# A change to a kernel

A Trainium2 kernel in raw Bass. Each change is traced through the code before it is run; then its result is given, and at the end why.

## The reference

~~~python
import numpy as np
import jax
import jax.numpy as jnp
def _softmax(x, axis=-1):
    return jax.nn.softmax(x, axis=axis)
def _gelu(x):
    return jax.nn.gelu(x, approximate=True)
def _silu(x):
    return jax.nn.silu(x)
def _sigmoid(x):
    return jax.nn.sigmoid(x)
def _layernorm(x, axis=-1, eps=1e-05):
    m = jnp.mean(x, axis=axis, keepdims=True)
    v = jnp.var(x, axis=axis, keepdims=True)
    return (x - m) / jnp.sqrt(v + eps)
def _scatter_add(tgt, idx, src, axis=0):
    return tgt.at[idx].add(src)
def _segment_sum(src, seg, n):
    return jax.ops.segment_sum(src, seg, n)
kernel_name = 'mk_macaron_d1_jaxref_r4_484ca6'
def setup_inputs(seed: int=0):
    np.random.seed(seed)
    _w = jnp.asarray
    def _L0_attn_setup():
        import jax, jax.numpy as jnp
        import numpy as np
        B, T, D = (4, 512, 256)
        H = 4
        K = D // H
        V = D // H
        M = 64
        GATE_LOGIT_NORMALIZER = 8.0
        NORM_EPS = 1e-05
        def _swish(x):
            return x * jax.nn.sigmoid(x)
        def _gsa_recurrence(q, k, v, s, g, scale):
            b, t, h, dk = q.shape
            dv = v.shape[-1]
            m = s.shape[-1]
            def step(carry, inp):
                hk, hv = carry
                q_t, k_t, v_t, s_t, g_t = inp
                ge = jnp.exp(g_t)
                hk = hk * ge[:, :, None, :] + k_t[..., :, None] * s_t[..., None, :]
                logits = jnp.einsum('bhk,bhkm->bhm', q_t * scale, hk)
                p = jax.nn.softmax(logits, axis=-1)
                hv = hv * ge[..., :, None] + s_t[..., :, None] * v_t[..., None, :]
                o_t = jnp.einsum('bhm,bhmv->bhv', p, hv)
                return ((hk, hv), o_t)
            init = (jnp.zeros((b, h, dk, m), q.dtype), jnp.zeros((b, h, m, dv), q.dtype))
            xs = tuple((jnp.moveaxis(a, 1, 0) for a in (q, k, v, s, g)))
            _, o = jax.lax.scan(step, init, xs)
            return jnp.moveaxis(o, 0, 1)
        key = jax.random.key(seed)
        ks = jax.random.split(key, 6)
        sc = lambda n: 1.0 / np.sqrt(n)
        return {'x': jax.random.normal(ks[0], (B, T, D), jnp.float32), 'Wq': jax.random.normal(ks[1], (D, H * K), jnp.float32) * sc(D), 'Wk': jax.random.normal(ks[2], (D, H * K), jnp.float32) * sc(D), 'Wv': jax.random.normal(ks[3], (D, H * V), jnp.float32) * sc(D), 'Wf': jax.random.normal(ks[4], (D, H * M), jnp.float32) * sc(D), 'g_norm_w': jnp.ones((V,), jnp.float32), 'Wo': jax.random.normal(ks[5], (H * V, D), jnp.float32) * sc(H * V)}
    _L0_attn_in = _L0_attn_setup()
    def _L0_ffn_setup():
        import jax, jax.numpy as jnp
        import numpy as np
        D_MODEL, D_FF, D2, DL = (256, 1024, 64, 64)
        D1 = D_FF // D2
        BATCH, SEQ = (2, 256)
        KERNEL_SCALE = D2 ** 0.5
        key = jax.random.key(seed)
        ks = jax.random.split(key, 7)
        xav = lambda k, shape, fan: jax.random.normal(k, shape, jnp.float32) * (2.0 / sum(fan)) ** 0.5
        x = jax.random.normal(ks[0], (BATCH, SEQ, D_MODEL), jnp.float32)
        m1 = xav(ks[1], (D_MODEL, DL), (D_MODEL, DL))
        m2 = xav(ks[2], (DL, D1, D2), (DL, D_FF))
        mb = jax.random.normal(ks[3], (D1, D2), jnp.float32)
        w1 = xav(ks[4], (D_MODEL, D1, D2), (D_MODEL, D_FF))
        w2 = xav(ks[5], (D2, D1, D_MODEL), (D_FF, D_MODEL)) * KERNEL_SCALE
        b2 = jax.random.normal(ks[6], (D_MODEL,), jnp.float32)
        return {'x': x, 'm1': m1, 'm2': m2, 'mb': mb, 'w1': w1, 'w2': w2, 'b2': b2}
    _L0_ffn_in = _L0_ffn_setup()
    _d = {'L0_attn_x': _L0_attn_in['x'], 'L0_attn_Wq': _L0_attn_in['Wq'], 'L0_attn_Wk': _L0_attn_in['Wk'], 'L0_attn_Wv': _L0_attn_in['Wv'], 'L0_attn_Wf': _L0_attn_in['Wf'], 'L0_attn_g_norm_w': _L0_attn_in['g_norm_w'], 'L0_attn_Wo': _L0_attn_in['Wo'], 'L0_ffn_m1': _L0_ffn_in['m1'], 'L0_ffn_m2': _L0_ffn_in['m2'], 'L0_ffn_mb': _L0_ffn_in['mb'], 'L0_ffn_w1': _L0_ffn_in['w1'], 'L0_ffn_w2': _L0_ffn_in['w2'], 'L0_ffn_b2': _L0_ffn_in['b2']}
    _x0 = _d['L0_attn_x']
    _d['L0_attn_x'] = jax.random.normal(jax.random.fold_in(jax.random.key(seed), 1), (32, 512, 256), dtype=_x0.dtype)
    del _x0
    return _d
def reference(L0_attn_x, L0_attn_Wq, L0_attn_Wk, L0_attn_Wv, L0_attn_Wf, L0_attn_g_norm_w, L0_attn_Wo, L0_ffn_m1, L0_ffn_m2, L0_ffn_mb, L0_ffn_w1, L0_ffn_w2, L0_ffn_b2):
    def _L0_attn_ref(x, Wq, Wk, Wv, Wf, g_norm_w, Wo):
        import jax, jax.numpy as jnp
        import numpy as np
        B, T, D = (4, 512, 256)
        H = 4
        K = D // H
        V = D // H
        M = 64
        GATE_LOGIT_NORMALIZER = 8.0
        NORM_EPS = 1e-05
        def _swish(x):
            return x * jax.nn.sigmoid(x)
        def _gsa_recurrence(q, k, v, s, g, scale):
            b, t, h, dk = q.shape
            dv = v.shape[-1]
            m = s.shape[-1]
            def step(carry, inp):
                hk, hv = carry
                q_t, k_t, v_t, s_t, g_t = inp
                ge = jnp.exp(g_t)
                hk = hk * ge[:, :, None, :] + k_t[..., :, None] * s_t[..., None, :]
                logits = jnp.einsum('bhk,bhkm->bhm', q_t * scale, hk)
                p = jax.nn.softmax(logits, axis=-1)
                hv = hv * ge[..., :, None] + s_t[..., :, None] * v_t[..., None, :]
                o_t = jnp.einsum('bhm,bhmv->bhv', p, hv)
                return ((hk, hv), o_t)
            init = (jnp.zeros((b, h, dk, m), q.dtype), jnp.zeros((b, h, m, dv), q.dtype))
            xs = tuple((jnp.moveaxis(a, 1, 0) for a in (q, k, v, s, g)))
            _, o = jax.lax.scan(step, init, xs)
            return jnp.moveaxis(o, 0, 1)
        b, t, d = x.shape
        q = _swish((x @ Wq).reshape(b, t, H, K))
        k = _swish((x @ Wk).reshape(b, t, H, K))
        v = (x @ Wv).reshape(b, t, H, V)
        f = jax.nn.log_sigmoid((x @ Wf).reshape(b, t, H, M)) / GATE_LOGIT_NORMALIZER
        s = 1.0 - jnp.exp(f)
        o = _gsa_recurrence(q, k, v, s, f, scale=K ** (-0.5))
        o = o * jax.lax.rsqrt(jnp.mean(o * o, axis=-1, keepdims=True) + NORM_EPS) * g_norm_w
        return o.reshape(b, t, H * V) @ Wo
    def _L0_ffn_ref(x, m1, m2, mb, w1, w2, b2):
        import jax, jax.numpy as jnp
        import numpy as np
        D_MODEL, D_FF, D2, DL = (256, 1024, 64, 64)
        D1 = D_FF // D2
        BATCH, SEQ = (2, 256)
        KERNEL_SCALE = D2 ** 0.5
        x_shape = x.shape
        xf = x.reshape(-1, x_shape[-1])
        d1 = w1.shape[1]
        lr = xf @ m1
        mask_logits = jnp.einsum('bl,lxy->bxy', lr, m2) + mb
        quant_mask = jnp.argmax(mask_logits, axis=-1)
        w1p = jnp.transpose(w1, (1, 2, 0))
        w2p = jnp.transpose(w2, (1, 0, 2))
        j = jnp.arange(d1)[None, :]
        w = w1p[j, quant_mask]
        mid = jnp.einsum('ai,aji->aj', xf, w)
        relu = jax.nn.relu(mid)
        v = w2p[j, quant_mask]
        res = jnp.einsum('ai,aij->aj', relu, v) + b2
        return res.reshape(x_shape)
    x = L0_attn_x
    x = x + 0.5 * _L0_ffn_ref(_layernorm(x, axis=-1), L0_ffn_m1, L0_ffn_m2, L0_ffn_mb, L0_ffn_w1, L0_ffn_w2, L0_ffn_b2)
    x = x + _L0_attn_ref(_layernorm(x, axis=-1), L0_attn_Wq, L0_attn_Wk, L0_attn_Wv, L0_attn_Wf, L0_attn_g_norm_w, L0_attn_Wo)
    x = x + 0.5 * _L0_ffn_ref(_layernorm(x, axis=-1), L0_ffn_m1, L0_ffn_m2, L0_ffn_mb, L0_ffn_w1, L0_ffn_w2, L0_ffn_b2)
    return x
_drawn_inputs = setup_inputs
def setup_inputs(seed=0):
    import zlib
    import numpy as np
    out = dict(_drawn_inputs(seed))
    spreads = {'L0_attn_g_norm_w': (1.0, 0.2)}
    factors = {'L0_attn_Wq': 8.0, 'L0_attn_Wk': 8.0}
    for name, (base, spread) in spreads.items():
        noise = np.random.default_rng([zlib.crc32(name.encode()), seed]).standard_normal(out[name].shape)
        drawn = base * np.exp(spread * noise) if base else spread * noise
        out[name] = jnp.asarray(drawn.astype(out[name].dtype))
    for name, factor in factors.items():
        out[name] = (out[name] * factor).astype(out[name].dtype)
    return out
~~~

## The kernel

This version passes the check below. Parts that the changes do not touch are left out, as marked.

~~~python
from contextlib import ExitStack
import concourse.bass as bass
from concourse import mybir
P = 128
class Tile:
    def __init__(self, n0, base, tiles, i=None, unroll=2):
        self.n = n0 if i is None else i * unroll + n0
        self.row = self.n - base
        self.slot = n0 % 2
        self.half = n0 // 2 if i is None else i * (unroll // 2) + n0 // 2
        self.ring = n0 % 4
        self.chunk = (n0 - base) % 4
        self.quarter = n0 // 4 if i is None else i * (unroll // 4) + n0 // 4
        self.seq = (n0 - base) // 4 if i is None else i * (unroll // 4) + (n0 - base) // 4
        self.last = base + tiles
    def has(self, lag):
        return not isinstance(self.n, int) or 0 <= self.n - lag < self.last
def after(eng, sem, tile, lag=0):
    if tile.has(lag):
        eng.wait_ge(sem, tile.n + (1 - lag))
def after_dma(eng, sems, tile, lag=0):
    if tile.has(lag):
        eng.wait_ge(sems[tile.slot], tile.half * 16 + 16 * (1 - lag // 2))
def after_ring_dma(eng, sems, tile, lag=0):
    if tile.has(lag):
        back, ring = divmod(tile.ring - lag, 4)
        eng.wait_ge(sems[ring], tile.quarter * 16 + 16 * (1 + back))
class Phase:
    def __init__(self, stages, tiles, base, unroll, longest_lag, starts_at, opening=None, closing=None):
        self.stages = [(*entry, 0)[:3] for entry in stages]
        self.tiles, self.base, self.unroll, self.starts_at = tiles, base, unroll, starts_at
        self.opening, self.closing = opening, closing
        low = min(o for _, o, _ in self.stages)
        high = max(o for _, o, _ in self.stages)
        self.first, self.end = -high, tiles - low
        self.loop_from = -(-(longest_lag - low) // unroll) * unroll
        self.trips = (tiles - high - self.loop_from) // unroll
        self.loop_to = self.loop_from + self.trips * unroll
    def step(self, s, i=None):
        if s == self.first and self.opening:
            self.opening()
        for stage, offset, extra in self.stages:
            if i is not None or 0 <= s + offset < self.tiles + extra:
                stage(Tile(self.base + s + offset, self.base, self.tiles, i, self.unroll))
        if s == self.end - 1 and self.closing:
            self.closing()
# ... lines 47 to 58 left out
def build(nc, a, out, tiles, d_model, d_ff, d2, d_low, heads):
    f32, f16, bf16 = mybir.dt.float32, mybir.dt.float16, mybir.dt.bfloat16
# ... lines 61 to 75 left out
    HD = d_model // heads
    PAIRS = d_model // P
    CHUNKS = 4
    GATE = 1.0 / 8.0
    QK_SCALE = float(HD) ** -0.5
    MIDDLE = P // 2
    ctx = ExitStack()
    with ctx:
        def sb(name, shape, dt=f32):
            return ctx.enter_context(nc.sbuf_tensor(name, shape, dt))
        def sem(name):
            return ctx.enter_context(nc.semaphore(name))
        def pair(name):
            return [sem(f"{name}0"), sem(f"{name}1")]
        def four(name):
            return [sem(f"{name}{r}") for r in range(4)]
# ... lines 92 to 103 left out
        eps_col = sb("eps_col", [P, 1])
        eps_sum_col = sb("eps_sum_col", [P, 1])
        ident32 = sb("ident32", [P, P])
# ... lines 107 to 114 stand in the diff
        x_res = sb("x_res", [P, 2, d_model])
        x_out = sb("x_out", [P, 2, d_model])
        step = sb("step", [P, GROUPS, d2 + 2], bf16)
        low_h1 = sb("low_h1", [P, 2, P], f16)
        low_hl = sb("low_hl", [P, 2, P], f16)
        runmax = sb("runmax", [P, d_ff])
# ... lines 121 to 126 stand in the diff
        loaded = {n: sem(f"loaded_{n}") for n in names + ["b2", "wqkfv", "wo", "g"]}
        mb_rows_placed = sem("mb_rows_placed")
# ... lines 129 to 154 left out
            def stats(self, dve, t, made=None):
                after(dve, self.centred, t, lag=2)
                after(dve, self.var_eps_made, t, lag=2)
                if made is None:
                    after_dma(dve, self.loaded, t)
                else:
                    after(dve, made, t)
                nc.vector.bn_stats(self.stats_sb[:, t.slot], self.x[:, t.slot]).then_inc(self.stats_made, 1)
# ... lines 163 to 166 left out
            def centre(self, pool, t):
                after(pool, self.moments_made, t)
                nc.gpsimd.tensor_tensor(self.var_eps[:, t.slot], self.moments[:, t.slot, 1:2], eps_col[:, 0:1],
                                        ALU.add).then_inc(self.var_eps_made, 1)
                after(pool, self.var_eps_made, t)
                after(pool, self.low_made, t, lag=2)
                nc.gpsimd.tensor_tensor(self.rstd[:, t.slot], self.var_eps[:, t.slot], minus_half[:, 0:1],
                                        ALU.pow).then_inc(self.rstd_made, 1)
                nc.gpsimd.tensor_tensor(self.xc[:, t.slot], self.x[:, t.slot],
                                        self.moments[:, t.slot, 0:1].broadcast_to([P, d_model]), ALU.subtract
                                        ).then_inc(self.centred, 1)
# ... lines 178 to 188 left out
            def turn(self, sp, t, read):
                if isinstance(t.n, int):
                    after(sp, self.low_made, t)
                    after(sp, read, t, lag=4)
                sp.dma_start_transpose(self.xT_hl[:, t.ring].rearrange("p n k t -> p (n k) t"),
                                       self.xn_hl[:, t.slot].rearrange("p n d -> p (n d)")
                                       ).then_inc(self.xT_turned[t.ring], 16)
        norm = Norm("ffn", x_in)
        norm2 = Norm("att", x_out)
        with ExitStack() as staging:
# ... lines 199 to 255 left out
            def make_attention_consts(pool):
# ... lines 257 to 266 left out
                nc.gpsimd.memset(half_f[:, :], 1.0).then_inc(masks_zeroed, 1)
                pool.wait_ge(masks_zeroed, 3)
                nc.gpsimd.affine_select(out=half_f[:, :], in_=half_f[:, :], compare_op=ALU.is_ge,
# ... lines 270 to 277 stand in the diff
                nc.gpsimd.tensor_scalar(ramp16[:, :], tri_f[:, :], GATE, None, ALU.mult).then_inc(masks_made, 1)
                nc.gpsimd.memset(own_head[:, :], 0.0).then_inc(masks_zeroed, 1)
                pool.wait_ge(masks_zeroed, 4)
                for h in range(P // HD):
                    nc.gpsimd.memset(own_head[h * HD:(h + 1) * HD, h * HD:(h + 1) * HD], 1.0
# ... lines 283 to 289 stand in the diff
                nc.scalar.activation(m2_high2[:, :], m2_f[:, :], ACT.Copy, scale=S_LOW).then_inc(highs_made, 1)
            def round_up(act):
                act.wait_ge(loaded["w1"], 16)
                nc.scalar.activation(w1_hl[:, 0], w1_f[:, :, :], ACT.Copy, scale=S_UP).then_inc(highs_made, 1)
            def round_down(act):
                act.wait_ge(loaded["w2"], 32)
                nc.scalar.activation(w2_hl[:, 0], w2_f[:, :, :], ACT.Copy, scale=S_DOWN).then_inc(highs_made, 1)
                act.wait_ge(loaded["b2"], 16)
                nc.scalar.activation(half_b2[:, :], b2_f[:, :], ACT.Copy, scale=0.5).then_inc(highs_made, 1)
            def round_attention(act):
                act.wait_ge(loaded["wqkfv"], 64)
                nc.scalar.activation(wqkfv_hl[:, 0], wqkfv_f[:, :, :, :].rearrange("p k n d -> p k (n d)"),
                                     ACT.Copy, scale=S_ATT).then_inc(highs_made, 1)
                act.wait_ge(wo_scaled, 1)
                nc.scalar.activation(wo_hl[:, 0], wo_f[:, :, :], ACT.Copy, scale=S_ATT).then_inc(highs_made, 1)
# ... lines 305 to 357 left out
        def first_only(prepare, eng):
            def stage(t):
                if isinstance(t.n, int) and t.n == 0:
                    prepare(eng)
            return stage
        def ffn_phase(src, dst, base, starts_at, low_ps, res_ps, projected=None):
# ... lines 364 to 366 left out
            D = d_model
# ... lines 368 to 373 left out
            def on_sync(sp):
                def load_residual(t):
                    after(sp, out_made, t, lag=2)
                    sp.dma_start(x_res[:, t.slot], src_t[t.row]).then_inc(res_loaded[t.slot], 16)
                def store(t):
                    after(sp, out_made, t)
                    sp.dma_start(dst_t[t.row], x_out[:, t.slot]).then_inc(out_stored[t.slot], 16)
# ... lines 381 to 387 stand in the diff
                    else:
                        for s in range(2):
                            sp.wait_ge(att_stored[s], 16 * 16)
                def finish_stores():
# ... lines 392 to 404 stand in the diff
                return Phase(stages, tiles, base, UNROLL, LONGEST_LAG, starts_at, begin, finish_stores)
            def on_gpsimd(pool):
                def add_bias(t):
                    if is_first(t):
                        pool.wait_ge(highs_made, 5)
                    after_dma(pool, res_loaded, t)
# ... lines 411 to 418 stand in the diff
            def on_scalar(act):
# ... lines 420 to 424 left out
                def low_high(t):
                    after(act, low_done, t)
                    after(act, logits_done, t, lag=2)
# ... lines 428 to 453 stand in the diff
            def on_vector(dve):
                groups = runmax[:, :].rearrange("p (g d) -> p g d", g=GROUPS)
                def first_max(t):
# ... lines 457 to 460 left out
                    nc.vector.tensor_tensor_scan(runmax[:, :], restart[:, :], logits_ps[:, :], FLOOR,
                                                 ALU.add, ALU.max).then_inc(runmax_made, 1)
# ... lines 463 to 474 left out
                def mid_low(t):
                    after(dve, mid_high_made, t)
                    nc.vector.scalar_tensor_tensor(midT_hl[:, t.slot, 1], mid_ps[t.slot], 0.0,
                                                   midT_hl[:, t.slot, 0], ALU.max,
                                                   ALU.subtract).then_inc(mid_low_made, 1)
                def low_low(t):
                    after(dve, low_high_made, t)
                    nc.vector.tensor_tensor(low_hl[d_low:P, t.slot], low_ps[d_low:P, :],
                                            low_hl[d_low:P, t.slot], ALU.subtract).then_inc(low_low_made, 1)
                def finish(t):
# ... lines 485 to 489 left out
                    nc.vector.scalar_tensor_tensor(x_out[:, t.slot],
                                                   res_ps, FFN_SCALE,
                                                   x_res[:, t.slot], ALU.mult, ALU.add).then_inc(out_made, 1)
                def low_of_x1(t):
# ... lines 494 to 501 stand in the diff
                              (lambda t: norm.low(dve, t), 4), (first_only(rest_of_low_rank_out, dve), 4),
                              (first_only(rest_of_up, dve), 3), (mid_low, 0), (low_low, 2), (first_max, 1),
# ... lines 504 to 507 left out
                stages = [(finish, -2), (lambda t: norm.stats(dve, t), 5), (low_low, 2), (first_max, 1),
# ... lines 509 to 511 left out
            def on_tensor(pe):
# ... lines 513 to 606 left out
                if in_first:
                    stages = [(up, 0), (pick, 0), (project_vf, -5), (low_rank, 2), (mask_logits, 1),
                              (project_qk, -5), (down, -1)]
                else:
                    stages = [(mask_logits, 1), (low_rank, 2), (up, 0), (pick, 0), (down, -1)]
                return Phase(stages, tiles, base, UNROLL, LONGEST_LAG, starts_at)
            return on_sync, on_gpsimd, on_scalar, on_vector, on_tensor
        def attention_phase(src, projected, dst, starts_at):
# ... lines 615 to 617 left out
            D = d_model
            fb = sb
            bank_G, bank_T, bank_state, bank_pair = bank(0), bank(1), bank(2), bank(3, 2)
            bank_logits, bank_PtT, bank_o = bank(5), bank(6), bank(7)
            L_ps, col_ps = bank_logits[:, 0:D], bank_logits[:, D:D + PAIRS]
            o_ps, out_ps = bank_o[:, 0:D], bank_o[:, D:2 * D]
            PtT_ps = bank_PtT[:, 0:D]
# ... lines 625 to 636 stand in the diff
            decay_own = fb("decay_own", [P, 4, D])
            decay_col = fb("decay_col", [P, 4, PAIRS])
            St = fb("St", [P, 4, D])
# ... lines 640 to 653 left out
            o_sum_eps = fb("o_sum_eps", [P, 2, heads])
            o_rms = fb("o_rms", [P, 2, heads])
# ... lines 656 to 662 stand in the diff
                return ap.rearrange("p (h m) -> p h m", h=heads)
            def pairs_of(ap):
# ... lines 665 to 667 left out
            LATER = range(1, CHUNKS)
            EARLIER = range(0, CHUNKS - 1)
            def after_chunk(eng, sem, t, counted, lag=0):
                chunk = (t.chunk - lag) % CHUNKS
                if chunk in counted and t.has(lag):
                    seq = t.seq + (t.chunk - lag) // CHUNKS
                    eng.wait_ge(sem, seq * len(counted) + chunk - counted[0] + 1)
            def after_last_chunk(eng, sem, t, counted, lag):
                if (t.chunk - lag) % CHUNKS not in counted:
# ... lines 677 to 688 stand in the diff
                def store(t):
                    after(sp, S["att_res_added"], t)
                    sp.dma_start(dst_t[t.row], x_out[:, t.slot]).then_inc(att_stored[t.slot], 16)
                def turn_o(t):
                    if isinstance(t.n, int):
                        after(sp, S["o_low_made"], t)
                    sp.dma_start_transpose(oT[:, t.slot].rearrange("p n k t -> p (n k) t"),
                                           o_hl[:, t.slot].rearrange("p n d -> p (n d)")
                                           ).then_inc(oT_turned[t.ring], 16)
# ... lines 698 to 714 stand in the diff
                    if t.chunk:
                        after_chunk(pool, S["decay_rows_made"], t, LATER)
                        after_chunk(pool, S["Hk_made"], t, LATER, lag=4)
                        nc.gpsimd.tensor_tensor(
                            pairs_of(decay_own[:, t.ring]), pairs_of(decay_rows[:, t.ring]),
                            own_head[:, :].rearrange("p (a c) -> p a c", a=1).broadcast_to([P, PAIRS, P]),
                            ALU.mult).then_inc(S["decay_own_made"], 1)
                def weight(t):
                    after(pool, S["prob_made"], t)
                    after(pool, S["PtT_done"], t, lag=2)
                    nc.gpsimd.tensor_tensor(Pt[:, t.slot], prob[:, t.slot], expG[:, t.ring],
                                            ALU.mult).then_inc(S["Pt_made"], 1)
                def rms(t):
                    after(pool, S["o_sum_made"], t)
                    nc.gpsimd.tensor_tensor(o_sum_eps[:, t.slot], o_sum[:, t.slot],
                                            eps_sum_col[:, :].broadcast_to([P, heads]),
                                            ALU.add).then_inc(S["o_sum_eps_made"], 1)
# ... lines 732 to 734 left out
                                            ALU.pow).then_inc(S["o_rms_made"], 1)
                    after(pool, S["o_rms_made"], t)
# ... lines 737 to 766 stand in the diff
                    nc.scalar.activation(expnG[:, t.slot], G_ps, ACT.Exp, scale=-1.0
                                         ).then_inc(S["expnG_made"], 1)
                    after(act, S["Pt_made"], t, lag=4)
                    nc.scalar.activation(expG[:, t.ring], G_ps, ACT.Exp).then_inc(S["expG_made"], 1)
# ... lines 771 to 778 left out
                def evacuate_T(t):
# ... lines 780 to 784 left out
                def softmax_exp(t):
# ... lines 786 to 788 left out
                    for h in range(heads):
                        cols = slice(h * HD, (h + 1) * HD)
                        last = nc.scalar.activation(prob[:, t.slot, cols], logit[:, t.slot, cols], ACT.Exp,
                                                    bias=minus_top[:, t.slot, h:h + 1],
                                                    accum_out=total[:, t.slot, h:h + 1])
                    last.then_inc(S["prob_made"], 1)
                def evacuate_PtT(t):
                    after(act, S["PtT_done"], t)
                    after(act, S["o_done"], t, lag=2)
                    nc.scalar.activation(PtT[:, t.slot], pairs_of(PtT_ps), ACT.Copy).then_inc(S["PtT_made"], 1)
                def square(t):
# ... lines 800 to 803 left out
                def o_high(t):
                    after(act, S["o_norm_made"], t)
# ... lines 806 to 827 stand in the diff
                    if isinstance(t.n, int) and t.n == 0:
# ... lines 829 to 897 left out
                def o_low(t):
                    after(dve, S["o_high_made"], t)
                    nc.vector.tensor_tensor(o_hl[:, t.slot, 1], o_norm[:, t.slot], o_hl[:, t.slot, 0],
                                            ALU.subtract).then_inc(S["o_low_made"], 1)
                def finish(t):
                    after(dve, S["proj_done"], t)
                    after_dma(dve, res_loaded, t)
                    after_dma(dve, att_stored, t, lag=2)
                    nc.vector.scalar_tensor_tensor(x_out[:, t.slot], out_ps, HD ** 0.5 / S_ATT,
# ... lines 907 to 913 stand in the diff
                def is_first(t):
                    return isinstance(t.n, int) and t.n == 0
                def transpose_kSt(t):
# ... lines 917 to 921 left out
                    for n, rows in enumerate((qkv[:, t.ring, 1], St[:, t.ring])):
                        for a in range(PAIRS):
                            at = (n * PAIRS + a) * P
                            last = nc.tensor.transpose(bank_T[:, at:at + P], rows[:, a * P:(a + 1) * P],
                                                       ident32[:, :])
                    last.then_inc(S["T_done"], 1)
                def head_products(which, left, right, done):
                    for z in range(2):
                        rows = slice(z * HD, (z + 1) * HD)
# ... lines 931 to 973 left out
                def update_states(t):
                    if t.chunk < CHUNKS - 1:
                        after_last_chunk(pe, S["state_sum_made"], t, EARLIER, lag=1)
                        k, v = qkv[:, t.ring, 1], qkv[:, t.ring, 2]
                        for n, (left, right) in enumerate(((k, St[:, t.ring]), (St[:, t.ring], v))):
                            for a in range(PAIRS):
                                cols = slice(a * P, (a + 1) * P)
                                at = (n * PAIRS + a) * P
                                last = nc.tensor.matmul(bank_state[:, at:at + P], left[:, cols], right[:, cols],
                                                        start=True, stop=True)
                        last.then_inc(S["update_done"], 1)
                def log_gate_sums(t):
# ... lines 986 to 1016 stand in the diff
                        pe.wait_ge(highs_made, 7)
# ... lines 1018 to 1023 left out
                def transpose_Pt(t):
                    after(pe, S["Pt_made"], t)
                    after(pe, S["PtT_made"], t, lag=1)
                    for a in range(PAIRS):
                        last = nc.tensor.transpose(PtT_ps[:, a * P:(a + 1) * P], Pt[:, t.slot, a * P:(a + 1) * P],
                                                   ident32[:, :])
                    last.then_inc(S["PtT_done"], 1)
# ... lines 1031 to 1034 left out
            return on_sync, on_gpsimd, on_scalar, on_vector, on_tensor
        res_loaded, out_stored, att_stored = pair("res_loaded"), pair("out_stored"), pair("att_stored")
# ... lines 1037 to 1044 stand in the diff
            "inv_total_made", "Pt_made", "PtT_done", "PtT_made",
            "update_done", "state_sum_made", "Hk_made", "Hv_made",
# ... lines 1047 to 1052 left out
        unpicked_made, mid_picked = sem("unpicked_made"), sem("mid_picked")
        mid_high_made, mid_low_made = sem("mid_high_made"), sem("mid_low_made")
# ... lines 1055 to 1064 stand in the diff
        sync_3, gpsimd_3, scalar_3, vector_3, tensor_3 = ffn_phase(
            x2, out, tiles, SECOND_AT, bank(0)[:, 0:P], bank(7)[:, 0:d_model])
# ... lines 1067 to 1101 left out
    tokens, d_model = arrays["in_L0_attn_x"].shape
# ... lines 1103 to 1108 left out
~~~

## The check

Each version is built for the chip and then run in the instruction-level simulator with its race detector on. The run must end, and the outputs must be finite and agree with the reference within bounds. A version can fail by a data race, a semaphore race, a deadlock, NaN or inf, wrong values, a read of memory that it has not written, or a refusal by the build. The simulator fills memory that was never written with NaN and refuses most reads of bytes that still belong to an earlier tile.

## Change 1, to the kernel above

~~~diff
--- before.py
+++ after.py
@@ -107,8 +107,7 @@
         wqkfv_hl = sb("wqkfv_hl", [P, 2, KD, 4 * d_model], f16)
         wo_hl = sb("wo_hl", [P, 2, KD, d_model], f16)
         ramp16 = sb("ramp16", [P, P], f16)
-        late16 = sb("late16", [P, P], f16)
-        early16 = sb("early16", [P, P], f16)
+        ones16 = sb("ones16", [P, P], f16)
         causal = sb("causal", [P, P])
         own_head = sb("own_head", [P, P])
         x_in = sb("x_in", [P, 2, d_model])
@@ -121,6 +120,10 @@
         unpicked = sb("unpicked", [P, 2, d_ff], bf16)
         midT_hl = sb("midT_hl", [P, 2, 2, KF, P], f16)
         qkvf_out = sb("qkvf_out", [P, 2, 4, d_model])
+        absgate = sb("absgate", [P, 2, d_model])
+        lnone = sb("lnone", [P, 2, d_model])
+        logsig = sb("logsig", [P, 2, d_model])
+        gates_out = sb("gates_out", [P, 2, 2, d_model])
         att_x_res = sb("att_x_res", [P, 2, d_model])
         att_x_out = sb("att_x_out", [P, 2, d_model])
         names = ["w1", "w2", "m1", "m2", "mb"]
@@ -270,8 +273,7 @@
                                         fill=0.0, base=MIDDLE - 1, pattern=[[0, P]],
                                         channel_multiplier=-1).then_inc(masks_made, 1)
                 pool.wait_ge(masks_made, 3)
-                nc.gpsimd.tensor_scalar(early16[:, :], half_f[:, :], GATE, None, ALU.mult)
-                nc.gpsimd.tensor_scalar(late16[:, :], half_f[:, :], -GATE, GATE, ALU.mult, ALU.add)
+                nc.gpsimd.memset(ones16[:, :], GATE)
                 nc.gpsimd.tensor_tensor(tri_f[:, :], causal[:, :], half_f[:, :],
                                         ALU.subtract).then_inc(masks_made, 1)
                 pool.wait_ge(masks_made, 4)
@@ -283,7 +285,7 @@
                                      ).then_inc(masks_made, 1)
                 pool.wait_ge(masks_made, MASKS)
             def round_low_rank(act):
-                nc.scalar.preload_act_table_set("silu_and_others")
+                nc.scalar.preload_act_table_set("natural_log_exp_and_others")
                 act.wait_ge(loaded["m1"], 32)
                 nc.scalar.activation(m1_hl[:, 0], m1_f[:, :, :], ACT.Copy, scale=S_LOW).then_inc(highs_made, 1)
                 act.wait_ge(loaded["m2"], 32)
@@ -381,7 +383,10 @@
                 def store_projected(t):
                     after(sp, vf_scaled, t)
                     after(sp, swish_made, t)
-                    sp.dma_start(projected[t.row], qkvf_out[:, t.slot]).then_inc(qkvf_stored[t.slot], 16)
+                    sp.dma_start(projected[t.row], qkvf_out[:, t.slot, 0:3]).then_inc(qkvf_stored[t.slot], 16)
+                def store_gates(t):
+                    after(sp, S["gate_low"], t)
+                    sp.dma_start(gates_by_tile[t.row], gates_out[:, t.slot]).then_inc(gates_stored[t.slot], 16)
                 def begin():
                     if in_first:
                         load_low_rank_in(sp)
@@ -392,13 +397,15 @@
                     for s in range(2):
                         if in_first:
                             sp.wait_ge(qkvf_stored[s], 16 * tiles // 2)
+                            sp.wait_ge(gates_stored[s], 16 * tiles // 2)
                         sp.wait_ge(out_stored[s], 16 * (base + tiles) // 2)
                 if in_first:
                     stages = [(lambda t: norm.load(sp, t, src_t), 6), (first_only(load_up, sp), 5),
                               (load_residual, 0), (store, -2),
                               (lambda t: norm.turn(sp, t, mid_picked), 3), (first_only(load_down, sp), 3),
                               (first_only(load_attention, sp), 2),
-                              (lambda t: norm2.turn(sp, t, qk_projected), -4), (store_projected, -6)]
+                              (lambda t: norm2.turn(sp, t, qk_projected), -4), (store_projected, -6),
+                              (store_gates, -8)]
                 else:
                     stages = [(lambda t: norm.load(sp, t, src_t), 6), (load_residual, 0), (store, -2),
                               (lambda t: norm.turn(sp, t, mid_picked), 3)]
@@ -411,8 +418,14 @@
                     nc.gpsimd.tensor_tensor(x_res[:, t.slot], x_res[:, t.slot], half_b2[:, :],
                                             ALU.add).then_inc(res_biased, 1)
                 stages = [(add_bias, -1), (lambda t: norm.centre(pool, t), 5)]
+                def gate_low(t):
+                    after(pool, S["gate_high"], t)
+                    high_low = halves_of(gates_out[:, t.slot])
+                    nc.gpsimd.tensor_tensor(high_low[:, 1], logsig[:, t.slot], high_low[:, 0], ALU.subtract
+                                            ).then_inc(S["gate_low"], 1)
                 if in_first:
-                    stages += [(lambda t: norm2.centre(pool, t), -2), (first_only(make_attention_consts, pool), 0)]
+                    stages += [(lambda t: norm2.centre(pool, t), -2), (gate_low, -7),
+                               (first_only(make_attention_consts, pool), 0)]
                     return Phase(stages, tiles, base, UNROLL, LONGEST_LAG, starts_at,
                                  lambda: make_ffn_consts(pool))
                 return Phase(stages, tiles, base, UNROLL, LONGEST_LAG, starts_at)
@@ -428,26 +441,41 @@
                     nc.scalar.activation(low_hl[:, t.slot], low_ps, ACT.Copy).then_inc(low_high_made, 1)
                     nc.scalar.activation(low_h1[0:d_low, t.slot], low_ps[0:d_low, :],
                                          ACT.Copy).then_inc(low_h1_made, 1)
-                def is_late(t, rows):
-                    return isinstance(t.n, int) and t.row >= tiles - rows
                 def swish(t):
-                    if is_late(t, ROWS_BESIDE_ATTENTION - 1):
-                        nc.scalar.preload_act_table_set("silu_and_others")
+                    nc.scalar.preload_act_table_set("silu_and_others")
                     after(act, qk_projected, t)
                     nc.scalar.activation(qkvf_out[:, t.slot, 0:2], qkvf_ps[:, :].rearrange("p (n d) -> p n d", n=2),
                                          ACT.Silu, scale=1.0 / S_ATT).then_inc(swish_made, 1)
-                    if is_late(t, ROWS_BESIDE_ATTENTION):
-                        nc.scalar.preload_act_table_set("natural_log_exp_and_others")
+                    nc.scalar.preload_act_table_set("natural_log_exp_and_others")
+                def gate_softplus(t):
+                    after(act, vf_scaled, t)
+                    nc.scalar.activation(absgate[:, t.slot], qkvf_out[:, t.slot, 3], ACT.Abs
+                                         ).then_inc(S["gate_abs"], 1)
+                    after(act, S["gate_abs"], t)
+                    nc.scalar.activation(absgate[:, t.slot], absgate[:, t.slot], ACT.Exp, scale=-1.0
+                                         ).then_inc(S["gate_exp"], 1)
+                    after(act, S["gate_exp"], t)
+                    after(act, S["gate_logsig"], t, lag=2)
+                    nc.scalar.activation(lnone[:, t.slot], absgate[:, t.slot], ACT.Ln, bias=1.0
+                                         ).then_inc(S["gate_ln"], 1)
+                def gate_high(t):
+                    after(act, S["gate_logsig"], t)
+                    after_dma(act, gates_stored, t, lag=2)
+                    nc.scalar.activation(gates_out[:, t.slot, 1], logsig[:, t.slot], ACT.Exp, scale=GATE)
+                    nc.scalar.activation(halves_of(gates_out[:, t.slot])[:, 0], logsig[:, t.slot], ACT.Copy
+                                         ).then_inc(S["gate_high"], 1)
                 def scale_vf(t):
                     after(act, vf_projected, t)
                     after_dma(act, qkvf_stored, t, lag=2)
+                    after(act, S["gate_logsig"], t, lag=2)
                     nc.scalar.activation(qkvf_out[:, t.slot, 2:4], qkvf_ps[:, :].rearrange("p (n d) -> p n d", n=2),
                                          ACT.Copy, scale=1.0 / S_ATT).then_inc(vf_scaled, 1)
                 high = (lambda t: norm.high(act, t), 4)
                 if in_first:
                     stages = [high, (first_only(round_up, act), 3), (lambda t: norm2.high(act, t), -3),
                               (mid_high, 0), (scale_vf, -5), (low_high, 2), (first_only(round_down, act), 2),
-                              (swish, -5), (first_only(round_attention, act), -1)]
+                              (swish, -5), (gate_softplus, -5), (gate_high, -6),
+                              (first_only(round_attention, act), -1)]
                     return Phase(stages, tiles, base, UNROLL, LONGEST_LAG, starts_at,
                                  lambda: round_low_rank(act))
                 return Phase([high, (low_high, 2), (mid_high, 0)], tiles, base, UNROLL, LONGEST_LAG, starts_at)
@@ -494,8 +522,13 @@
                     after(dve, norm.stats_made, t, lag=-8)
                     after(dve, norm2.stats_made, t, lag=-1)
                     norm2.low(dve, t)
+                def gate_logsig(t):
+                    after(dve, S["gate_ln"], t)
+                    after(dve, S["gate_low"], t, lag=2)
+                    nc.vector.scalar_tensor_tensor(logsig[:, t.slot], qkvf_out[:, t.slot, 3], 0.0, lnone[:, t.slot],
+                                                   ALU.min, ALU.subtract).then_inc(S["gate_logsig"], 1)
                 if in_first:
-                    stages = [(finish, -2), (lambda t: norm.stats(dve, t), 5),
+                    stages = [(finish, -2), (gate_logsig, -6), (lambda t: norm.stats(dve, t), 5),
                               (lambda t: norm2.stats(dve, t, out_made), -2), (low_of_x1, -3),
                               (lambda t: norm.aggregate(dve, t), 5), (lambda t: norm2.aggregate(dve, t), -2),
                               (first_only(rest_of_low_rank_in, dve), 5), (first_only(first_parts_of_bias, dve), 5),
@@ -625,12 +658,8 @@
             G_ps, decay_ps = bank_G[:, 0:D], bank_G[:, D:2 * D]
             pair_ps = bank_pair[:, :].rearrange("p (z b c) -> p z b c", z=2, b=2)
             qkv = fb("qkv", [P, 4, 3, D])
-            gate = fb("gate", [P, 4, D])
-            absgate = fb("absgate", [P, 2, D])
-            lnone = fb("lnone", [P, 2, D])
-            logsig = fb("logsig", [P, 2, D])
-            gate_hl = fb("gate_hl", [P, 4, 2, D], f16)
-            keep = fb("keep", [P, 4, D])
+            gates = fb("gates", [P, 4, 2, D])
+            mixed = fb("mixed", [P, 4, 1, D])
             expG = fb("expG", [P, 4, D])
             expnG = fb("expnG", [P, 2, D])
             decay_rows = fb("decay_rows", [P, 4, D])
@@ -656,7 +685,8 @@
             o_norm = fb("o_norm", [P, 2, D])
             o_hl = fb("o_hl", [P, 2, 2, D], f16)
             oT = fb("oT", [P, 2, 2, KD, P], f16)
-            gate_loaded, qkv_loaded = four("gate_loaded"), four("qkv_loaded")
+            gates_loaded, mixed_loaded, qkv_loaded = four("gates_loaded"), four("mixed_loaded"), four("qkv_loaded")
+            mixed_rows = gates_d[MIDDLE:tiles * P - MIDDLE].rearrange("(t p) n d -> t p n d", p=P)
             res_loaded, x_res, x_out = pair("att_res_loaded"), att_x_res, att_x_out
             oT_turned = four("oT_turned")
             def heads_of(ap):
@@ -677,12 +707,17 @@
                     lag += 1
                 after_chunk(eng, sem, t, counted, lag)
             def on_sync(sp):
-                def load_gate(t):
-                    after(sp, S["gate_logsig"], t, lag=4)
-                    sp.dma_start(gate[:, t.ring], projected[t.row, :, 3]).then_inc(gate_loaded[t.ring], 16)
+                def load_gates(t):
+                    after(sp, S["St_made"], t, lag=4)
+                    sp.dma_start(gates[:, t.ring], gates_by_tile[t.row]).then_inc(gates_loaded[t.ring], 16)
+                def load_mixed(t):
+                    if t.chunk:
+                        after_chunk(sp, S["decay_col_done"], t, LATER, lag=4)
+                        sp.dma_start(mixed[:, t.ring], mixed_rows[t.row - 1, :, 0:1]
+                                     ).then_inc(mixed_loaded[t.ring], 16)
                 def load_qkv(t):
                     after(sp, S["o_done"], t, lag=4)
-                    sp.dma_start(qkv[:, t.ring], projected[t.row, :, 0:3]).then_inc(qkv_loaded[t.ring], 16)
+                    sp.dma_start(qkv[:, t.ring], projected[t.row]).then_inc(qkv_loaded[t.ring], 16)
                 def load_residual(t):
                     after(sp, S["att_res_added"], t, lag=2)
                     sp.dma_start(x_res[:, t.slot], src_t[t.row]).then_inc(res_loaded[t.slot], 16)
@@ -698,17 +733,15 @@
                 def begin():
                     for s in range(2):
                         sp.wait_ge(qkvf_stored[s], 16 * 16)
+                        sp.wait_ge(gates_stored[s], 16 * 16)
                         sp.wait_ge(out_stored[s], 16 * 16)
                 def finish_stores():
                     for s in range(2):
                         sp.wait_ge(att_stored[s], 16 * tiles // 2)
-                return Phase([(load_residual, -4), (load_qkv, 2), (load_gate, 6), (store, -5), (turn_o, -3)],
+                return Phase([(load_residual, -4), (load_qkv, 2), (load_gates, 4), (load_mixed, 4), (store, -5),
+                              (turn_o, -3)],
                              tiles, base, UNROLL, LONGEST_LAG, starts_at, begin, finish_stores)
             def on_gpsimd(pool):
-                def gate_low(t):
-                    after(pool, S["gate_high"], t)
-                    nc.gpsimd.tensor_tensor(gate_hl[:, t.ring, 1], logsig[:, t.slot], gate_hl[:, t.ring, 0],
-                                            ALU.subtract).then_inc(S["gate_low"], 1)
                 def is_first(t):
                     return isinstance(t.n, int) and t.n == 0
                 def own_decay(t):
@@ -737,30 +770,9 @@
                     after(pool, S["o_low_made"], t, lag=2)
                     nc.gpsimd.tensor_tensor(heads_of(o_norm[:, t.slot]), heads_of(o_raw[:, t.slot]),
                                             per_head(o_rms[:, t.slot]), ALU.mult).then_inc(S["o_norm_made"], 1)
-                return Phase([(rms, -2), (weight, 0), (gate_low, 4), (own_decay, 2)],
+                return Phase([(rms, -2), (weight, 0), (own_decay, 2)],
                              tiles, base, UNROLL, LONGEST_LAG, starts_at)
             def on_scalar(act):
-                def gate_abs(t):
-                    after_ring_dma(act, gate_loaded, t)
-                    nc.scalar.activation(absgate[:, t.slot], gate[:, t.ring], ACT.Abs
-                                         ).then_inc(S["gate_abs"], 1)
-                def gate_softplus(t):
-                    after(act, S["gate_abs"], t)
-                    nc.scalar.activation(absgate[:, t.slot], absgate[:, t.slot], ACT.Exp, scale=-1.0
-                                         ).then_inc(S["gate_exp"], 1)
-                    after(act, S["gate_exp"], t)
-                    after(act, S["gate_logsig"], t, lag=2)
-                    nc.scalar.activation(lnone[:, t.slot], absgate[:, t.slot], ACT.Ln, bias=1.0
-                                         ).then_inc(S["gate_ln"], 1)
-                def gate_high(t):
-                    after(act, S["gate_logsig"], t)
-                    after(act, S["G_done"], t, lag=3)
-                    after_chunk(act, S["decay_col_done"], t, LATER, lag=3)
-                    nc.scalar.activation(gate_hl[:, t.ring, 0], logsig[:, t.slot], ACT.Copy
-                                         ).then_inc(S["gate_high"], 1)
-                    after(act, S["St_made"], t, lag=4)
-                    nc.scalar.activation(keep[:, t.ring], logsig[:, t.slot], ACT.Exp, scale=GATE
-                                         ).then_inc(S["keep_made"], 1)
                 def exp_sums(t):
                     after(act, S["G_done"], t)
                     after(act, S["St_made"], t, lag=2)
@@ -806,22 +818,15 @@
                     after_ring_dma(act, oT_turned, t, lag=2)
                     nc.scalar.activation(o_hl[:, t.slot, 0], o_norm[:, t.slot], ACT.Copy
                                          ).then_inc(S["o_high_made"], 1)
-                return Phase([(evacuate_PtT, -1), (evacuate_T, 1), (square, -2), (gate_abs, 4),
-                               (gate_softplus, 4), (softmax_exp, 0), (o_high, -2),
-                               (gate_high, 4), (exp_sums, 2)],
+                return Phase([(evacuate_PtT, -1), (evacuate_T, 1), (square, -2),
+                               (softmax_exp, 0), (o_high, -2), (exp_sums, 2)],
                              tiles, base, UNROLL, LONGEST_LAG, starts_at)
             def on_vector(dve):
-                def gate_logsig(t):
-                    after(dve, S["gate_ln"], t)
-                    after(dve, S["gate_low"], t, lag=2)
-                    after(dve, S["keep_made"], t, lag=2)
-                    nc.vector.scalar_tensor_tensor(logsig[:, t.slot], gate[:, t.ring], 0.0, lnone[:, t.slot],
-                                                   ALU.min, ALU.subtract).then_inc(S["gate_logsig"], 1)
                 def make_St(t):
                     after(dve, S["expnG_made"], t)
-                    after(dve, S["keep_made"], t)
+                    after_ring_dma(dve, gates_loaded, t)
                     after(dve, S["o_done"], t, lag=4)
-                    nc.vector.scalar_tensor_tensor(St[:, t.ring], keep[:, t.ring], 1.0, expnG[:, t.slot],
+                    nc.vector.scalar_tensor_tensor(St[:, t.ring], gates[:, t.ring, 1], 1.0, expnG[:, t.slot],
                                                    ALU.subtract, ALU.mult, reverse0=True
                                                    ).then_inc(S["St_made"], 1)
                 def mask_AB(t):
@@ -907,7 +912,7 @@
                                                    x_res[:, t.slot], ALU.mult, ALU.add
                                                    ).then_inc(S["att_res_added"], 1)
                 return Phase([(divide_o, -2), (decay_Hv, 0), (sum_squares, -2), (scale_logits, 0),
-                               (gate_logsig, 4), (mask_AB, 1, 2), (finish, -5), (add_states, 0), (decay_Hk, 1), (o_low, -2),
+                               (mask_AB, 1, 2), (finish, -5), (add_states, 0), (decay_Hk, 1), (o_low, -2),
                                (invert_totals, 0), (make_St, 2)],
                              tiles, base, UNROLL, LONGEST_LAG, starts_at)
             def on_tensor(pe):
@@ -986,31 +991,28 @@
                     if is_first(t):
                         pe.wait_ge(masks_made, MASKS)
                         pe.wait_ge(out_made, tiles)
-                    after(pe, S["gate_low"], t)
+                    after_ring_dma(pe, gates_loaded, t)
                     after(pe, S["expG_made"], t, lag=1)
                     after_last_chunk(pe, S["decay_rows_made"], t, LATER, lag=1)
-                    now = gate_hl[:, t.ring]
-                    past = gate_hl[:, (t.ring - 1) % 4]
+                    now = halves_of(gates[:, t.ring])
                     for part in range(2):
                         last = nc.tensor.matmul(G_ps, ramp16[:, :], now[:, part],
                                                 start=(part == 0), stop=(part == 1))
                     if t.chunk:
-                        terms = [(late16, past), (early16, now)]
-                        for n, (ones, gates) in enumerate(terms):
-                            for part in range(2):
-                                last = nc.tensor.matmul(decay_ps, ones[:, :], gates[:, part],
-                                                        start=(n == 0 and part == 0), stop=(n == 1 and part == 1))
+                        after_ring_dma(pe, mixed_loaded, t)
+                        between = halves_of(mixed[:, t.ring])
+                        for part in range(2):
+                            last = nc.tensor.matmul(decay_ps, ones16[:, :], between[:, part],
+                                                    start=(part == 0), stop=(part == 1))
                     last.then_inc(S["G_done"], 1)
                     if t.chunk:
                         after(pe, S["logit_made"], t, lag=2)
                         after_last_chunk(pe, S["decay_col_made"], t, LATER, lag=1)
                         for a in range(PAIRS):
-                            for n, (ones, gates) in enumerate(terms):
-                                for part in range(2):
-                                    last = nc.tensor.matmul(col_ps[:, a:a + 1],
-                                                            gates[:, part, a * P:(a + 1) * P], ones[:, 0:1],
-                                                            start=(n == 0 and part == 0),
-                                                            stop=(n == 1 and part == 1))
+                            for part in range(2):
+                                last = nc.tensor.matmul(col_ps[:, a:a + 1],
+                                                        between[:, part, a * P:(a + 1) * P], ones16[:, 0:1],
+                                                        start=(part == 0), stop=(part == 1))
                         last.then_inc(S["decay_col_done"], 1)
                 def project_out(t):
                     if is_first(t):
@@ -1037,8 +1039,11 @@
         qk_projected, vf_projected = sem("qk_projected"), sem("vf_projected")
         swish_made, vf_scaled = sem("swish_made"), sem("vf_scaled")
         qkvf_stored, qkvf_ps = pair("qkvf_stored"), bank(7)
+        gates_stored = pair("gates_stored")
+        def halves_of(gates):
+            return gates[:, 0].bitcast(f16).rearrange("p (n d) -> p n d", n=2)
         S = {n: sem(n) for n in (
-            "gate_abs", "gate_exp", "gate_ln", "gate_logsig", "gate_high", "gate_low", "keep_made",
+            "gate_abs", "gate_exp", "gate_ln", "gate_logsig", "gate_high", "gate_low",
             "G_done", "expG_made", "expnG_made", "decay_rows_made", "decay_own_made",
             "decay_col_done", "decay_col_made", "St_made", "T_done", "T_made",
             "A_done", "B_done", "AB_masked", "L_done", "logit_made", "minus_top_made", "prob_made",
@@ -1055,10 +1060,11 @@
         res_done, res_biased, out_made = sem("res_done"), sem("res_biased"), sem("out_made")
         x1 = nc.dram_tensor("x1", [tiles * P, d_model], f32, kind="Internal").ap()
         x2 = nc.dram_tensor("x2", [tiles * P, d_model], f32, kind="Internal").ap()
-        projected = nc.dram_tensor("projected", [tiles, P, 4, d_model], f32, kind="Internal").ap()
+        projected = nc.dram_tensor("projected", [tiles, P, 3, d_model], f32, kind="Internal").ap()
+        gates_d = nc.dram_tensor("gates_d", [tiles * P, 2, d_model], f32, kind="Internal").ap()
+        gates_by_tile = gates_d.rearrange("(t p) n d -> t p n d", p=P)
         ATTENTION_AT = tiles + 3
         SECOND_AT = ATTENTION_AT + tiles + 3
-        ROWS_BESIDE_ATTENTION = tiles + 5 - (ATTENTION_AT - 4)
         sync_1, gpsimd_1, scalar_1, vector_1, tensor_1 = ffn_phase(
             a["x"], x1, 0, 0, bank(0)[:, d_model:d_model + P], bank(0)[:, 0:d_model], projected)
         sync_2, gpsimd_2, scalar_2, vector_2, tensor_2 = attention_phase(x1, projected, x2, ATTENTION_AT)
~~~

### Trace

1. Hunks in order.
 - `late16`, `early16` become `ones16` (f16).
 - `absgate`, `lnone`, `logsig`, `gates_out` are allocated early, two slots each.
 - The mask code becomes `memset(ones16, GATE)`. The opening table set becomes natural_log_exp.
 - SP, first phase: `store_projected` sends columns 0:3; `store_gates` (-8) is new; closing waits on `gates_stored`.
 - Pool: `gate_low` (-7). ACT: table loads per `swish`, `gate_softplus` (-5), `gate_high` (-6), one more wait in `scale_vf`. DVE: `gate_logsig` (-6).
 - Attention: rings `gates`, `mixed`; semaphores `gates_loaded`, `mixed_loaded`; `load_gates` and `load_mixed` (4). Gate stages and `keep_made` go. `make_St` and `log_gate_sums` read the new rings.
 - `gates_stored`, `halves_of`, `gates_d` are made; `projected` shrinks to three columns.

2. Names. `S`, `halves_of`, `gates_stored` and `gates_by_tile` belong to `build` and are assigned before the phase calls. The loop variable `gates` in `log_gate_sums` is gone, so the name means the ring there. Closed.

3. `ones16`. Does PE read it unordered? The memset has no increment; later Pool instructions raise `masks_made`, and PE waits for `MASKS`. The removed lines carried no increment either, so the count stands. The Trainium skill's GPSIMD page warns that cores run ahead between consecutive Pool instructions, but completion of an instruction needs all eight cores, and each core takes its shares in order, so the later increment covers the memset. No Pool instruction reads `ones16`.

4. Mathematics of `mixed`. `half_f` is 1 for p ≤ 63. The old sum took the last 64 rows of the past tile and the first 64 of this one, each times 1/8. `gates_d[64:16320]` has 127×128 rows; index row-1 starts at 64+128(row-1), exactly those rows. At row 127 the index is 126, the last. 0.125 is exact in f16. Chunk 0 loads none and reads none.

5. Bit layout. `gates_out[:, slot, 0]` is 1024 bytes; the bitcast gives 512 f16 as two halves of 256. ACT writes half 0, Pool half 1, ACT `Exp` fills column 1, so the whole store source is written. Could the pair look like an f32 NaN? An all-ones f32 exponent needs an f16 exponent of 31, so finite halves never do.

6. First-phase buffers, tile t.
 - `absgate`: Abs, then Exp in place, then Ln, each behind a self-wait. Before Abs(t), `scale_vf(t)` has waited for `gate_logsig(t-2)`, so Ln(t-2) is finished.
 - `lnone`: Ln waits for `gate_logsig` lag 2.
 - `qkvf_out[...,3]`: DVE reads after `gate_ln`; `scale_vf` of t+2 waits for that read and for `qkvf_stored`.
 - `logsig`: DVE overwrites after `gate_low(t-2)`. Pool had waited for `gate_high`, raised by the second of two in-order ACT reads, so both are covered.
 - `gates_out`: `after_dma(act, gates_stored, t, lag=2)` gives half·16: t=2 waits 16, t=127 waits 63·16. Pool's half follows `gate_high`.
 - `gates_stored[slot]`: store t+2 follows that wait, so one DMA per semaphore is in flight.

7. Deadlock in a middle step s. SP waits for `gate_low(s-8)`: Pool step s-1, then ACT step s-2, DVE step s-2, ACT step s-3, PE step s-3, whose transpose is SP step s-4. ACT `gate_high(s-6)` needs DVE's second stage of step s, which needs `gate_ln` from ACT step s-1 and `gate_low(s-8)` from Pool step s-1. `scale_vf(s-5)` needs `gate_logsig(s-7)` from DVE step s-1. The edges traced here point backwards or to an earlier stage, and ACT's wait on `gates_stored` is for SP's last stage of step s, which needs no more than DVE's first stage of step s and earlier steps, so no cycle.

8. Transposes in the loop carry no waits. Is their cover lost? SP `store` waits for `out_made(s-2)`, DVE step s, and DVE wrote `low(s+3)` and `low_of_x1(s-4)` in step s-1. In attention, SP `store` waits for `att_res_added(s-5)`, DVE step s, after `o_low(s-3)` in step s-1. The covers do not use the removed gate wait.

9. Tables. `swish` loads the silu set, then restores natural_log_exp, before Abs, Exp and Ln. The ScalarE page says a missing function gives wrong values silently; here every Exp and Ln, including attention's from step 129 beside the tail, runs after the restoration in queue order. The visible Copy calls use filler functions present in every set.

10. Phase overlap. Attention's SP now opens at step 127 (131-4) and waits 16·16 per slot, so tiles 0..31 are stored. By step 135 `load_gates` reaches tile 8; the closing then waits 1024 per slot. Does the closing hang? It needs `gate_low(127)`, Pool step 134, from ACT step 133. That ACT step needs attention gates of tile 4, loaded at SP step 131. All earlier than 135. The first phase's tail ends at 136 (SP), 135 (Pool), 134 (ACT, DVE); attention loops start no earlier than 131 plus lag 4 plus the stage depth, 137 or later, given that lags of 4 appear and bound the unseen `LONGEST_LAG`.

11. Ring `gates`. Readers are `G_ps` matmuls and `make_St`. `load_gates` waits `St_made` lag 4; St waits for `expnG_made`, which waits for `G_done`. Both readers finish. The column matmuls no longer read this ring, nor the past tile. The old gate waits on `G_done` and `decay_col_done` guarded only removed buffers.

12. Ring `mixed`. `after_chunk(..., LATER, lag=4)` for chunk 1, sequence q waits (q-1)·3+1, the same chunk one sequence back; `decay_col_done` follows the `G_done` matmuls on PE, so all reads are finished. `mixed_loaded[1..3]` gain 16 per sequence, and `quarter*16+16` asks that, given a base of 0, which the fresh semaphores of this phase imply.

13. PE flags. `decay_ps` shares bank 0 with `G_ps`, whose group is complete before the next start, and each `col_ps` column is one closed group. The waits on `expG_made`, `decay_rows_made`, `logit_made` and `decay_col_made` remain, so the banks stay guarded.

14. Side effects of removed waits. ACT's `exp_sums` loses `gate_logsig(s+4)`; the remaining waits include `Pt_made` and `St_made`, and `softmax_exp` before it reads DVE products of tile s. The decay evacuation lines are left out, so their own waits cannot be read.

15. Space. Attention buffers are made after `staging` closes and may reuse its bytes; the opening waits on stores of tile 31 come long after constants were rounded. Early tensors grow by 9,984 bytes, attention shrinks by 6,144; the total cannot be formed. Five semaphores net are added.

16. Weighing. No fault was found. The riskiest new access is the load of `gates` over bytes PE and DVE still read, closed by `after(sp, S["St_made"], t, lag=4)`; next is `mixed`, closed by the `decay_col_done` wait. Residual doubt lies in left-out decay and bank-7 lines and in unformed space totals. The forecast is a pass.

Verdict before the run: it passes the check (chance of passing: 80 in 100).

### Result

The version passed the check. It also gave the right result on a Trainium2 chip.

## Why change 1 passed

A near version produced NaN or inf:

~~~text
NonfiniteError: gates_out has 959 nan elements, 0.731658935546875%
~~~

From that version to this one (the hunks that bear on the fault; 6 others are left out):

~~~diff
--- before.py
+++ after.py
@@ -124,5 +124,5 @@
         lnone = sb("lnone", [P, 2, d_model])
         logsig = sb("logsig", [P, 2, d_model])
-        gates_out = sb("gates_out", [P, 2, 4, d_model], f16)
+        gates_out = sb("gates_out", [P, 2, 2, d_model])
         att_x_res = sb("att_x_res", [P, 2, d_model])
         att_x_out = sb("att_x_out", [P, 2, d_model])
@@ -461,6 +462,6 @@
                     after(act, S["gate_logsig"], t)
                     after_dma(act, gates_stored, t, lag=2)
-                    nc.scalar.activation(keep_of(gates_out[:, t.slot]), logsig[:, t.slot], ACT.Exp, scale=GATE)
-                    nc.scalar.activation(gates_out[:, t.slot, 0], logsig[:, t.slot], ACT.Copy
+                    nc.scalar.activation(gates_out[:, t.slot, 1], logsig[:, t.slot], ACT.Exp, scale=GATE)
+                    nc.scalar.activation(halves_of(gates_out[:, t.slot])[:, 0], logsig[:, t.slot], ACT.Copy
                                          ).then_inc(S["gate_high"], 1)
                 def scale_vf(t):
@@ -1038,6 +1041,6 @@
         qkvf_stored, qkvf_ps = pair("qkvf_stored"), bank(7)
         gates_stored = pair("gates_stored")
-        def keep_of(gates):
-            return gates[:, 2:4].rearrange("p n d -> p (n d)").bitcast(f32)
+        def halves_of(gates):
+            return gates[:, 0].bitcast(f16).rearrange("p (n d) -> p n d", n=2)
         S = {n: sem(n) for n in (
             "gate_abs", "gate_exp", "gate_ln", "gate_logsig", "gate_high", "gate_low",
@@ -1059,5 +1062,5 @@
         x2 = nc.dram_tensor("x2", [tiles * P, d_model], f32, kind="Internal").ap()
         projected = nc.dram_tensor("projected", [tiles, P, 3, d_model], f32, kind="Internal").ap()
-        gates_d = nc.dram_tensor("gates_d", [tiles * P, 4, d_model], f16, kind="Internal").ap()
+        gates_d = nc.dram_tensor("gates_d", [tiles * P, 2, d_model], f32, kind="Internal").ap()
         gates_by_tile = gates_d.rearrange("(t p) n d -> t p n d", p=P)
         ATTENTION_AT = tiles + 3
~~~

It holds because the tensor mixing f16 halves with an f32 factor is now typed by its f32 member. `gates_out` is `[P, 2, 2, d_model]` in f32: `Exp` writes column 1 as true f32, and `halves_of` bitcasts column 0 to f16. Such a word, read as f32, has an all-ones exponent only if its upper half has f16 exponent 31, which a finite half never has.

The near version typed `gates_out` as f16 and wrote the factor through `keep_of(...).bitcast(f32)`. Read as f16, the factor's low 16 bits are mantissa bits and can hold any pattern. The message fits: 959 is 0.731658935546875 % of 131072 = 128·4·256, one slot. One slot holds 32768 factors; about 1/32 of their low halves, roughly 1024, would have exponent 31. Upper halves of values between 0 and 1 cannot.

The message names `gates_out`, not the instruction, so the store of a slot is the likely reader. The layout comes from the code; that NaN in a typed view fails comes from the message. Whether the near version would harm a chip run is not run: its bytes look like the intended ones. The passing version did give the right result on the chip.

The trace in hindsight. Step 5 decided it: it asked whether the f16 pair could "look like an f32 NaN" and closed that with the exponent argument, the very risk the near version met in the opposite typing. Step 16 nonetheless ranked the `gates` ring as riskiest and did not name the typing. Recounted and right: 127×128 rows in step 4, 63·16 in step 6, 9,984 and 6,144 bytes and five semaphores in step 15. The pass settles, for this run, the doubts about the space total and the left-out decay and bank-7 lines. Step 10 rested on the unseen `LONGEST_LAG`, step 12 on an unseen base, step 14 on unseen evacuation lines.

To carry over. When one tensor packs f16 halves and f32 words under a bitcast, check what every bit pattern means in the type under which the tensor is moved: finite f16 pairs are never f32 NaN, but f32 words can be f16 NaN.
